# A change to a kernel

A Trainium2 kernel in Tile for eight cores. Each change is traced through the code before it is run; then its result is given, and at the end why.

## The inputs

From the reference program:

~~~python
kernel_name = 'mk_metaformer_d1_conv_nchw768_r4_93a065'
~~~

The reference program's inputs, by name, type and shape, before any split over the cores:

~~~text
x: bfloat16 [8, 192, 16, 16]
L0_conv_Wq: bfloat16 [192, 192]
L0_conv_Wk: bfloat16 [192, 192]
L0_conv_Wv: bfloat16 [192, 192]
L0_conv_Wb: bfloat16 [192, 12]
L0_conv_Wo: bfloat16 [192, 192]
L0_ffn_gate_w: bfloat16 [8, 192]
L0_ffn_gate_b: bfloat16 [8]
L0_ffn_w_fc: bfloat16 [8, 768, 192]
L0_ffn_b_fc: bfloat16 [8, 768]
L0_ffn_w_proj: bfloat16 [8, 192, 768]
L0_ffn_b_proj: bfloat16 [8, 192]
~~~

## The kernel

This version passes the check below.

~~~python
import numpy as np
import ml_dtypes
from concourse import mybir
import concourse.bass as bass
from concourse.libnrt import PhysicalAddress, get_dma_mask_from_physical, logical_to_physical_core_id
F32 = mybir.dt.float32
BF = mybir.dt.bfloat16
I32 = mybir.dt.int32
ACT = mybir.ActivationFunctionType
OP = mybir.AluOpType
AX = mybir.AxisListType
ALL = ("core_a", "core_b", "hbm")
H, D, NB, E, HID, C = 12, 16, 2, 8, 768, 192
GROUPS = [list(range(8))]
def input_shard_spec():
    return {
        "x": (ALL, None, None, None),
        "L0_ffn_w_fc": (ALL, None, None),
        "L0_ffn_w_proj": (ALL, None, None),
    }
def _masks():
    p = np.arange(128)[:, None]
    f = np.arange(128)[None, :]
    q, h = p % 64, np.arange(64)[None, :]
    same = (q // 32) == (h // 32)
    up = -1.0 * (same & (h > q))
    lo = -1.0 * (same & (h < q))
    inc = -1.0 * (same & (h >= q))
    head = -1.0 * ((p // 32) == (h // 16))
    eye = 1.0 * (p == f)
    return np.concatenate([eye, up, lo, inc, head, -head], axis=1).astype(ml_dtypes.bfloat16)
def kernel(tc, ins, outs):
    nc = tc.nc
    V, S, G, T = nc.vector, nc.scalar, nc.gpsimd, nc.tensor
    x_in = ins["x"]
    mask_dram = nc.inline_tensor(_masks())
    with tc.sbuf_pool(name="const", bufs=1) as cp, tc.sbuf_pool(name="work", bufs=2) as wp, \
            tc.psum_pool(name="ps", bufs=4) as pp:
        def bank(b, shape, dt=F32):
            return pp.tile(shape, dt, name=f"ps{b}", tag=f"ps{b}")
        warm = cp.tile([128, 2], F32, name="warm")
        V.memset(warm[:], 1.0)
        S.activation(warm[:, 1:2], warm[:, 0:1], ACT.Sqrt)
        xl = cp.tile([96, 2, 256], BF, name="xl")
        nc.sync.dma_start(out=xl[:], in_=x_in[0].rearrange("(k p) a b -> p k (a b)", p=96))
        mk = cp.tile([128, 448], BF, name="mk")
        nc.scalar.dma_start(out=mk[:], in_=mask_dram[:])
        wqkv = cp.tile([96, 2, 588], BF, name="wqkv")
        for i, (nm, n, eng) in enumerate((("L0_conv_Wk", 192, nc.sync), ("L0_conv_Wv", 192, nc.scalar),
                                          ("L0_conv_Wq", 192, nc.sync), ("L0_conv_Wb", 12, nc.scalar))):
            eng.dma_start(out=wqkv[:, :, 192 * i:192 * i + n], in_=ins[nm][:, :].rearrange("(k p) n -> p k n", p=96))
        wsrc1 = cp.tile([128, 6, C], BF, name="wsrc1")
        nc.sync.dma_start(out=wsrc1[:], in_=ins["L0_ffn_w_fc"][0].rearrange("(m p) c -> p m c", p=128))
        wsrc2 = cp.tile([96, 2, HID], BF, name="wsrc2")
        nc.scalar.dma_start(out=wsrc2[:], in_=ins["L0_ffn_w_proj"][0].rearrange("(k p) h -> p k h", p=96))
        wo = cp.tile([128, 3, C], BF, name="wo")
        V.memset(wo[:], 0.0)
        wo_src = ins["L0_conv_Wo"][:, :].rearrange("(g r e) n -> r e g n", r=4, e=16)
        for r in range(4):
            nc.sync.dma_start(out=wo[32 * r:32 * r + 16], in_=wo_src[r])
        gw = cp.tile([8, C], BF, name="gw")
        nc.sync.dma_start(out=gw[:], in_=ins["L0_ffn_gate_w"][:, :])
        gwT = cp.tile([97, 2, 8], BF, name="gwT")
        nc.sync.dma_start(out=gwT[96:97, 1, :], in_=ins["L0_ffn_gate_b"][:].unsqueeze(0))
        bproj = cp.tile([8, C], BF, name="bproj")
        nc.sync.dma_start(out=bproj[:], in_=ins["L0_ffn_b_proj"][:, :])
        w1T = cp.tile([97, 8, 2, HID], BF, name="w1T")
        nc.sync.dma_start(out=w1T[96:97, :, 1, :], in_=ins["L0_ffn_b_fc"][:, :].unsqueeze(0))
        w2T = cp.tile([128, 8, 6 * C], BF, name="w2T")
        kvr = [cp.tile([128, H, 32], BF, name=f"kv_{b}") for b in range(NB)]
        qpad = [cp.tile([128, H, 32], BF, name=f"qp_{b}") for b in range(NB)]
        for b in range(NB):
            V.memset(qpad[b][:], 0.0)
        sx = cp.tile([128, 8, 3, 4, 32], BF, name="sx")
        V.memset(sx[:], 0.0)
        lm = cp.tile([128, 8, 3, 4, 32], BF, name="lm")
        G.memset(lm[:], 0.0)
        M3s = [cp.tile([128, 4, 3, 128], BF, name=f"M3_{b}") for b in range(NB)]
        for b in range(NB):
            G.memset(M3s[b][:], 0.0)
        fin = [cp.tile([96, 8, 2, 128], BF, name=f"fin{b}") for b in range(NB)]
        for b in range(NB):
            G.memset(fin[b][:], 0.0)
        eye, minc, mhead = mk[:, 0:128], mk[:, 256:320], mk[:, 320:384]
        mpl = mk[:, 128:256].rearrange("p (s f) -> p s f", s=2)
        mpos = mk[:, 384:448].rearrange("p (h d) -> p h d", d=16).unsqueeze(1).broadcast_to([128, 3, 4, 16])
        w1s = cp.tile([96, 2, HID], BF, name="w1s")
        w2s = cp.tile([128, 6, 2, 96], BF, name="w2s")
        def prep_w1():
            for k in range(2):
                t = bank(1, [96, 6, 128], BF)
                for m in range(6):
                    T.transpose(t[:, m, :], wsrc1[:, m, 96 * k:96 * k + 96], eye)
                S.copy(w1s[:, k, :].rearrange("p (m f) -> p m f", m=6), t[:])
        def prep_w2():
            for i in range(2):
                t = bank(1, [128, 3, 2, 96], BF)
                for m in range(3):
                    for k in range(2):
                        T.transpose(t[:, m, k, :], wsrc2[:, k, 128 * (3 * i + m):128 * (3 * i + m) + 128], eye[0:96, 0:96])
                S.copy(w2s[:, 3 * i:3 * i + 3], t[:])
        def rsqrt16(dst, src, tmp):
            V.tensor_scalar(dst.bitcast(I32), src.bitcast(I32), -0.5, 1597463007.0, OP.mult, OP.add)
            for c in (3.0, 12.0):
                V.scalar_tensor_tensor(tmp, dst, src, dst, OP.mult, OP.mult)
                V.scalar_tensor_tensor(dst, tmp, c, dst, OP.subtract, OP.mult)
        def rsqrt(dst, src, tmp):
            V.tensor_scalar(dst.bitcast(I32), src.bitcast(I32), -0.5, 1597463007.0, OP.mult, OP.add)
            for _ in range(2):
                V.tensor_tensor(tmp, dst, dst, OP.mult)
                V.scalar_tensor_tensor(tmp, tmp, -0.5, src, OP.mult, OP.mult)
                V.scalar_tensor_tensor(dst, tmp, 1.5, dst, OP.add, OP.mult)
        ag1 = cp.tile([128, NB, 2], F32, name="ag1")
        eps1 = cp.tile([128, 1], F32, name="eps1")
        V.memset(eps1[:], 1e-6)
        rs1 = cp.tile([128, NB], F32, name="rs1")
        xts, r1, uT = [], [], []
        for b in range(NB):
            xt = bank(b, [128, C], BF)
            for k in range(2):
                T.transpose(xt[:, 96 * k:96 * k + 96], xl[:, k, 128 * b:128 * b + 128], eye[0:96, 0:96])
            st = wp.tile([128, 6], F32, name="st1")
            V.bn_stats(st[:], xt[:])
            V.bn_aggr(ag1[:, b, :], st[:])
            xts.append(xt)
        sd1 = cp.tile([128, NB], F32, name="sd1")
        S.activation(sd1[:], ag1[:, :, 1], ACT.Sqrt, bias=eps1[:])
        S.activation(warm[:, 1:2], sd1[:, 0:1], ACT.Gelu_apprx_tanh)
        V.reciprocal(rs1[:], sd1[:])
        for b in range(NB):
            u = wp.tile([128, C], BF, name="u")
            V.tensor_scalar(u[:], xts[b][:], ag1[:, b, 0:1], rs1[:, b:b + 1], OP.subtract, OP.mult)
            ut = bank(b, [96, 2, 128], BF)
            for k in range(2):
                T.transpose(ut[:, k, :], u[:, 96 * k:96 * k + 96], eye)
            t = cp.tile([96, 2, 128], BF, name=f"uT_{b}")
            V.tensor_copy(t[:], ut[:])
            uT.append(t)
            r = cp.tile([128, C], F32, name=f"r1_{b}")
            V.tensor_tensor(r[:], xts[b][:], u[:], OP.add)
            r1.append(r)
        def project(b):
            pkv = bank(b, [128, 384])
            pqb = bank(b, [128, 204])
            for t, lo, n in ((pkv, 0, 384), (pqb, 384, 204)):
                for k in range(2):
                    T.matmul(t[:], uT[b][:, k, :], wqkv[:, k, lo:lo + n], start=k == 0, stop=k == 1)
            th = wp.tile([128, 588], F32, name="th0")
            z = wp.tile([128, 3, 192], F32, name="z")
            S.activation(th[:, 0:384], pkv[:], ACT.Tanh, scale=0.5)
            S.activation(th[:, 384:588], pqb[:], ACT.Tanh, scale=0.5)
            V.scalar_tensor_tensor(z[:, 0:2].rearrange("p s d -> p (s d)"), th[:, 0:384], 1.0, pkv[:], OP.add, OP.mult)
            V.scalar_tensor_tensor(z[:, 2], th[:, 384:576], 1.0, pqb[:, 0:192], OP.add, OP.mult)
            return th, z
        def bc(t, n):
            return t.unsqueeze(2).broadcast_to([128, n, 16])
        def root(n, name):
            return [wp.tile([128, n], F32, name=f"{name}{i}", bufs=1) for i in range(3)]
        def beta(dst, th):
            V.tensor_scalar(dst, th[:, 576:588], 1.0000001192, 0.5, OP.add, OP.mult)
        def write_kv(b, z, rk, rb, sb, tmp):
            V.scalar_tensor_tensor(tmp[:, 12:24], rb, -1.0, sb, OP.mult, OP.mult)
            V.tensor_tensor(tmp[:, 0:12], tmp[:, 12:24], rk, OP.mult)
            return V.tensor_tensor(kvr[b][:].rearrange("p h (s d) -> p s h d", s=2), z[:, 0:2].rearrange("p s (h d) -> p s h d", d=16),
                                   tmp[:, 0:24].rearrange("p (s h) -> p s h", s=2).unsqueeze(3).broadcast_to([128, 2, 12, 16]), OP.mult)
        def write_q(b, z, rq):
            V.tensor_tensor(qpad[b][:, :, 0:16], z[:, 2].rearrange("p (h d) -> p h d", d=16), bc(rq, 12), OP.mult)
        def spin(n, src, b=1, width=256):
            w = bank(b, [128, width])
            for _ in range(n):
                T.matmul(w[:], src[:, 0:128], src[:, 128:128 + width], start=True, stop=True)
        stt = cp.tile([128, 9, 3, 16], BF, name="stt")
        V.memset(stt[:, 0], 0.0)
        for r in range(4):
            V.tensor_copy(stt[32 * r:32 * r + 32, 0], eye[32 * r:32 * r + 32, 32 * r + 16:32 * r + 32].unsqueeze(1).broadcast_to([32, 3, 16]))
        xfT = cp.tile([97, 2, 256], BF, name="xfT")
        V.memset(xfT[96:97, 1, :], 1.0)
        oT = [cp.tile([96, 2, 128], BF, name=f"oT{b}") for b in range(NB)]
        def in_order(insts):
            for p, q in zip(insts, insts[1:]):
                tc.add_manual_dep(q.ins, p.ins.name, mybir.DependencyInfo(mybir.DependencyClass.NoSync, mybir.DependencyReason.DATA),
                                  reason="row tiles swap banks")
        def swapped(jobs0, jobs1):
            out = []
            for u, v in zip(jobs0, jobs1):
                out += [v(1), u(0)]
            for u, v in zip(jobs0, jobs1):
                out += [v(0), u(1)]
            in_order(out)
            return out[-1]
        last = []
        ots = []
        def turn(b, src, name):
            o = wp.tile([128, 3, 128], BF, name=name)
            t = bank(b, [128, 3, 128], BF)
            for g in range(3):
                m = T.transpose(t[:, g, :], src[:, 4 * g:4 * g + 4, :].rearrange("p h d -> p (h d)"), eye)
                if b:
                    in_order([last[3], m])
            V.tensor_copy(o[:], t[:])
            return o
        def gram(b, kT, oT_, name):
            dst = wp.tile([128, 4, 3, 64], BF, name=name)
            gps = [bank(b, [128, 3, 64]) for _ in range(4)]
            for g in range(3):
                for a in range(2):
                    h = slice(64 * a, 64 * a + 64)
                    for r in range(4):
                        p = slice(32 * r, 32 * r + 16)
                        T.matmul(gps[r][h, g, :], kT[p, g, h], oT_[p, g, h], start=True, stop=True)
            for r in range(4):
                S.copy(dst[:, r], gps[r][:])
            return dst
        def keys(b):
            kT = turn(b, kvr[b], "kT")
            QP = wp.tile([128, 4, 2, 3, 64], BF, name="QP0")
            gsb = gram(b, kT, kT, "gsb")
            for r in range(4):
                V.tensor_tensor(QP[:, r], gsb[:, r].unsqueeze(1).broadcast_to([128, 2, 3, 64]),
                                mpl.unsqueeze(2).broadcast_to([128, 2, 3, 64]), OP.mult)
            return kT, QP
        def queries(b, kT):
            qT = turn(b, qpad[b], "qT")
            GT = wp.tile([128, 4, 3, 64], BF, name="GT")
            gsb2 = gram(b, kT, qT, "gsb2")
            for r in range(4):
                G.tensor_tensor(GT[:, r], gsb2[:, r], minc.unsqueeze(1).broadcast_to([128, 3, 64]), OP.mult)
            return qT, GT
        def square(b, M, lev):
            N = wp.tile([128, 4, 2, 3, 64], BF, name=f"QP{lev}")
            for i in range(2):
                ts = [bank(b, [128, 2, 3, 64]) for _ in range(2)]
                jobs = []
                for j in range(2):
                    def job(a, s, g, j=j):
                        h = slice(64 * a, 64 * a + 64)
                        r = 2 * i + j
                        return T.matmul(ts[j][h, s, g, :], M[h, r, 1 - s, g, :], M[h, r, s, g, :], start=True, stop=True)
                    jobs.append([(lambda a, s=s, g=g, job=job: job(a, s, g)) for s in range(2) for g in range(3)])
                last.append(swapped(*jobs))
                for j in range(2):
                    (V.tensor_copy if b == 0 and j == 1 else S.copy)(N[:, 2 * i + j], ts[j][:])
            return N
        th0, z0 = project(0)
        ss, rn, tmp = root(24, "a")
        sq0 = wp.tile([128, 192], F32, name="sq0", bufs=1)
        first_sq = S.square(sq0[:], z0[:, 0])
        beta(ss[:, 12:24], th0)
        V.tensor_reduce(ss[:, 0:12], sq0[:].rearrange("p (h d) -> p h d", d=16), AX.X, OP.add)
        V.tensor_scalar(ss[:, 0:12], ss[:, 0:12], 4e-6, None, OP.add)
        rsqrt(rn[:], ss[:], tmp[:])
        first_kv = write_kv(0, z0, rn[:, 0:12], rn[:, 12:24], ss[:, 12:24], tmp)
        kT0, QP0 = keys(0)
        with tc.issue_after(first_sq.ins), tc.issue_after(first_kv.ins):
            th1, z1 = project(1)
        ss, rn, tmp = root(48, "b")
        sq1 = wp.tile([128, 3, 192], F32, name="sq1", bufs=1)
        with tc.issue_after(first_sq.ins):
            S.square(sq1[:, 2], z0[:, 2])
        S.square(sq1[:, 0], z1[:, 0])
        S.square(sq1[:, 1], z1[:, 2])
        prep_w1()
        prep_w2()
        with tc.issue_after(first_kv.ins):
            beta(ss[:, 36:48], th1)
            V.tensor_reduce(ss[:, 0:36], sq1[:].rearrange("p s (h d) -> p (s h) d", d=16), AX.X, OP.add)
            V.tensor_scalar(ss[:, 0:36], ss[:, 0:36], 4e-6, None, OP.add)
            rsqrt(rn[:], ss[:], tmp[:])
            write_kv(1, z1, rn[:, 0:12], rn[:, 36:48], ss[:, 36:48], tmp)
            write_q(0, z0, rn[:, 24:36])
            write_q(1, z1, rn[:, 12:24])
        gt = bank(0, [96, 2, 8], BF)
        for k in range(2):
            T.transpose(gt[:, k, :], gw[:, 96 * k:96 * k + 96], eye[0:8, 0:8])
        S.copy(gwT[0:96], gt[:])
        with tc.collective(replica_groups=GROUPS, shared_outs=[w1T[0:96], w2T[:]], sems=2) as cc:
            i1 = cc.remote_dma_broadcast_einops(w1T[0:96], w1s[:], remote_sem=cc.sems[0], repeat="R p k h -> S p R k h")
            i2 = cc.remote_dma_broadcast_einops(w2T[:], w2s[:].rearrange("p m k c -> p (m k c)"), remote_sem=cc.sems[1], repeat="R p f -> S p R f")
            cc.wait_inc(cc.sems[0], i1, acquire=[w1T[0:96]])
            cc.wait_inc(cc.sems[1], i2, acquire=[w2T[:]])
        def delta(b):
            def square_full(M):
                N = M3s[b]
                ts = [bank(b, [128, 2, 3, 64]) for _ in range(2)]
                jobs = []
                for j in range(2):
                    def job(a, r, g, j=j):
                        h = slice(64 * a, 64 * a + 64)
                        return T.matmul(ts[j][h, r, g, :], M[h, 2 * j + r, 1, g, :], M[h, 2 * j + r, 0, g, :], start=True, stop=True)
                    jobs.append([(lambda a, r=r, g=g, job=job: job(a, r, g)) for r in range(2) for g in range(3)])
                last.append(swapped(*jobs))
                for j in range(2):
                    for a in range(2):
                        h = slice(64 * a, 64 * a + 64)
                        (V.tensor_copy if b == 0 and j == 1 and a == 1 else S.copy)(N[h, 2 * j:2 * j + 2, :, h], ts[j][h])
                return N
            def app_full(Yin, M, Yadd, name):
                o = wp.tile([128, H, 32], BF, name=name)
                view = [t[:].rearrange("p (g r) d -> p r g d", r=4) for t in (o, Yadd)]
                for j in range(2):
                    t = bank(b, [128, 2, 3, 32])
                    for r in range(2):
                        for g in range(3):
                            T.matmul(t[:, r, g, :], M[:, 2 * j + r, g, :], Yin[:, 4 * g + 2 * j + r, :], start=True, stop=True)
                    V.tensor_tensor(view[0][:, 2 * j:2 * j + 2], t[:], view[1][:, 2 * j:2 * j + 2], OP.add)
                return o
            def app(Yin, M, Yadd, name):
                o = wp.tile([128, H, 32], BF, name=name)
                view = [t[:].rearrange("p (g r) d -> p r g d", r=4) for t in (o, Yadd)]
                ts = [bank(b, [128, 2, 3, 32]) for _ in range(2)]
                jobs = []
                for j in range(2):
                    def job(a, r, g, j=j):
                        h = slice(64 * a, 64 * a + 64)
                        return T.matmul(ts[j][h, r, g, :], M[h, 2 * j + r, 0, g, :], Yin[h, 4 * g + 2 * j + r, :], start=True, stop=True)
                    jobs.append([(lambda a, r=r, g=g, job=job: job(a, r, g)) for r in range(2) for g in range(3)])
                swapped(*jobs)
                for j in range(2):
                    V.tensor_tensor(view[0][:, 2 * j:2 * j + 2], ts[j][:], view[1][:, 2 * j:2 * j + 2], OP.add)
                return o
            kT, QP = (kT0, QP0) if b == 0 else keys(b)
            Y = kvr[b]
            M1 = square(b, QP, 1)
            Y1 = app(Y, QP, Y, "Y1")
            qT, GT = queries(b, kT)
            M2 = square(b, M1, 2)
            Y2 = app(Y1, M1, Y1, "Y2")
            M3 = square_full(M2)
            Y3 = app(Y2, M2, Y2, "Y3")
            Ya = app_full(Y3, M3, Y3, "Ya")
            Yb = app_full(Ya, M3, Y3, "Yb")
            Yf = app_full(Yb, M3, Y3, "Yf")
            lps = [bank(b, [128, 3, 64]) for _ in range(4)]
            for g in range(3):
                for c in range(4):
                    p = slice(32 * c, 32 * c + 32)
                    T.matmul(lps[c][:, g, :].rearrange("p (h d) -> p h d", d=16), Yf[p, 4 * g:4 * g + 4, :].rearrange("p r d -> p (r d)"), kvr[b][p, 4 * g:4 * g + 4, 0:16], start=True, stop=True)
            def operator(c):
                V.tensor_tensor(lm[:, 4 * b + c, :, :, 0:16], lps[c][:].rearrange("p g (h d) -> p g h d", d=16),
                                mhead.rearrange("p (h d) -> p h d", d=16).unsqueeze(1).broadcast_to([128, 3, 4, 16]), OP.mult)
            qo = wp.tile([128, 3, 128], BF, name="qo")
            ot = wp.tile([128, 3, 128], BF, name="ot")
            def expand(i):
                V.tensor_tensor(sx[:, i, :, :, 0:16], stt[:, i].unsqueeze(2).broadcast_to([128, 3, 4, 16]), mpos, OP.mult)
            def out(c0, c1):
                op_ = bank(b, [128, 3, 32 * (c1 - c0)])
                for g in range(3):
                    for c in range(c0, c1):
                        T.matmul(op_[:, g, 32 * (c - c0):32 * (c - c0) + 32], sx[:, 4 * b + c, g].rearrange("p a d -> p (a d)"),
                                 qo[:, g, 32 * c:32 * c + 32], start=True, stop=True)
                S.mul(ot[:, :, 32 * c0:32 * c1], op_[:], -0.5)
            operator(0)
            expand(4 * b)
            qop = []
            for c in range(3):
                i = 4 * b + c
                sp = bank(b, [128, 3, 16])
                for g in range(3):
                    T.matmul(sp[:, g, :], lm[:, i, g].rearrange("p a d -> p (a d)"), stt[:, i, g, :], start=True, stop=True)
                V.tensor_tensor(stt[:, i + 1], sp[:], stt[:, i], OP.add)
                if c < 2 or b == 0:
                    operator(c + 1)
                expand(i + 1)
                if c < 2:
                    qop.append(bank(b, [128, 3, 64]))
                    h = slice(64 * c, 64 * c + 64)
                    for g in range(3):
                        for r in range(4):
                            T.matmul(qop[c][32 * r:32 * r + 32, g, :], Yf[h, 4 * g + r, :], GT[h, r, g, :], start=True, stop=True)
                    t = slice(64 * c, 64 * c + 64)
                    V.tensor_tensor(qo[:, :, t], qop[c][:], qT[:, :, t], OP.add)
            out(0, 3)
            out(3, 4)
            if b == 0:
                sp = bank(b, [128, 3, 16])
                for g in range(3):
                    T.matmul(sp[:, g, :], lm[:, 3, g].rearrange("p a d -> p (a d)"), stt[:, 3, g, :], start=True, stop=True)
                V.tensor_tensor(stt[:, 4], sp[:], stt[:, 3], OP.add)
            ots.append(ot)
            yp = bank(b, [128, C])
            for g in range(3):
                T.matmul(yp[:], ot[:, g, :], wo[:, g, :], start=g == 0, stop=g == 2)
            x1 = wp.tile([128, C], F32, name="x1")
            V.tensor_tensor(x1[:], yp[:], r1[b][:], OP.add)
            return x1
        def gate(b, x1):
            tok = slice(128 * b, 128 * b + 128)
            st = wp.tile([128, 6], F32, name="st")
            ag = wp.tile([128, 2], F32, name="ag")
            sm = wp.tile([128, 3], F32, name="sm")
            xf = wp.tile([128, C], BF, name="xf")
            V.bn_stats(st[:], x1[:])
            V.bn_aggr(ag[:], st[:])
            V.tensor_scalar(sm[:, 0:1], ag[:, 1:2], 1e-5, None, OP.add)
            rsqrt16(sm[:, 1:2], sm[:, 0:1], sm[:, 2:3])
            V.tensor_scalar(xf[:], x1[:], ag[:, 0:1], sm[:, 1:2], OP.subtract, OP.mult)
            ft = bank(b, [96, 2, 128], BF)
            for k in range(2):
                T.transpose(ft[:, k, :], xf[:, 96 * k:96 * k + 96], eye)
            V.tensor_scalar(xfT[0:96, :, tok], ft[:], 0.0625, None, OP.mult)
            sc = bank(b, [128, 8])
            T.matmul(sc[:], xfT[0:96, 0, tok], gwT[0:96, 0, :], start=True, stop=False)
            T.matmul(sc[:], xfT[:, 1, tok], gwT[:, 1, :], start=False, stop=True)
            scs = wp.tile([128, 8], F32, name="scs")
            m8 = wp.tile([128, 8], F32, name="m8")
            nb_ = wp.tile([128, 1], F32, name="nb")
            th = wp.tile([128, 8], F32, name="th")
            msk = wp.tile([128, 8], F32, name="msk")
            comb = wp.tile([128, 8], F32, name="comb")
            combb = wp.tile([128, 8], BF, name="combb")
            V.tensor_copy(scs[:], sc[:])
            V.max(m8[:], scs[:])
            V.tensor_scalar(nb_[:], m8[:, 0:1], m8[:, 1:2], -0.5, OP.add, OP.mult)
            S.activation(th[:], scs[:], ACT.Tanh, bias=nb_[:])
            V.tensor_scalar(msk[:], scs[:], m8[:, 1:2], 0.5, OP.is_ge, OP.mult)
            V.scalar_tensor_tensor(comb[:], th[:], 1.0, msk[:], OP.add, OP.mult)
            V.tensor_copy(combb[:], comb[:])
            return comb, combb
        def bias(b, acc, combb):
            ctp = bank(b, [8, 128], BF)
            T.transpose(ctp[:], combb[:], eye)
            combT = wp.tile([8, 128], BF, name="combT")
            V.tensor_copy(combT[:], ctp[:])
            bp = bank(b, [128, C])
            T.matmul(bp[:], combT[:], bproj[:], start=True, stop=True)
            V.tensor_tensor(acc[:], bp[:], acc[:], OP.add)
        def experts(b, x1, comb, combb):
            tok = slice(128 * b, 128 * b + 128)
            hT = wp.tile([128, 48, 128], BF, name="hT")
            accb = wp.tile([128, C], BF, name="accb")
            def fc(q):
                f = bank(b, [128, 4, 128])
                for j in range(4):
                    e, mm = divmod(4 * q + j, 6)
                    T.matmul(f[:, j, :], w1T[0:96, e, 0, 128 * mm:128 * mm + 128], xfT[0:96, 0, tok], start=True, stop=False)
                    T.matmul(f[:, j, :], w1T[:, e, 1, 128 * mm:128 * mm + 128], xfT[:, 1, tok], start=False, stop=True)
                S.activation(hT[:, 4 * q:4 * q + 4, :], f[:], ACT.Gelu_apprx_tanh)
            def proj(e, acc):
                p2 = bank(b, [128, C])
                for m in range(6):
                    T.matmul(p2[:], hT[:, 6 * e + m, :], w2T[:, e, C * m:C * m + C], start=m == 0, stop=m == 5)
                V.scalar_tensor_tensor(accb[:] if e == 7 else acc[:], p2[:], comb[:, e:e + 1], acc[:], OP.mult, OP.add)
            for q in range(12):
                fc(q)
                if q % 3 == 2 and q > 2:
                    proj(2 * (q // 3) - 2, x1)
                    proj(2 * (q // 3) - 1, x1)
                if q == 8:
                    bias(b, x1, combb)
            proj(6, x1)
            proj(7, x1)
            ft = bank(b, [96, 2, 128], BF)
            for k in range(2):
                T.transpose(ft[:, k, :], accb[:, 96 * k:96 * k + 96], eye)
            V.tensor_copy(oT[b][:], ft[:])
        x1s, gates = [], []
        for b in range(NB):
            x1s.append(delta(b))
            if b == 0:
                with tc.high_priority(offset=-5000):
                    spin(18, ots[0][:].rearrange("p g t -> p (g t)"), 0, 128)
            gates.append(gate(b, x1s[b]))
        with tc.collective(replica_groups=GROUPS, shared_outs=[fin[0][:], fin[1][:]], sems=2) as cc:
            for b in range(NB):
                experts(b, x1s[b], *gates[b])
                for arm in tc.SwitchCoreId([mybir.EngineType.Pool], n=128):
                    base = arm.logical - arm.logical % 8
                    dst = logical_to_physical_core_id(base)
                    pa = PhysicalAddress.from_phys(dst)
                    r = arm.logical % 8
                    cc.remote_dma(fin[b][:, r], oT[b][:], remote_sem=cc.sems[b], pid=pa.pnc, routing_id=pa.rid,
                                  dma_engine_mask=get_dma_mask_from_physical(arm.pa.phys, dst))
                    if r == 0:
                        tot = sum(bin(get_dma_mask_from_physical(logical_to_physical_core_id(base + q), dst)).count("1") for q in range(8))
                        cc.wait_inc(cc.sems[b], tot, acquire=[fin[b][:]])
                o = outs[0][:, :, 8 * b:8 * b + 8, :].rearrange("b (k p) y z -> p b k (y z)", p=96)
                nc.sync.dma_start(out=o, in_=fin[b][:])
~~~

## The check

Each version is built for the chip and then run in the instruction-level simulator with its race detector on. The run must end, and the outputs must be finite and agree with the reference within bounds. A version can fail by a data race, a semaphore race, a deadlock, NaN or inf, wrong values, a read of memory that it has not written, or a refusal by the build. The simulator fills memory that was never written with NaN and refuses most reads of bytes that still belong to an earlier tile. Tile gives a tile its slot at its first write; tiles of one tag take their slots in the order in which the code first writes them, while other ready work may be reordered; a deadlock over slots is found when the kernel is built. The race detector takes semaphore waits and drains, with what follows from them, as order. Queue order serves between TensorE's matmuls and transposes, except in the row-tile case below; on another engine it does not order a compute instruction's write after an earlier compute instruction's read, whatever the distance. It also counts as data races, when nothing orders them, two engines on one PSUM bank and 32-partition quadrant, reads included; two matmuls from different row tiles of one tiling mode into one bank and quadrant; and two Pool instructions in which different Q7 cores both read or both write the same 16 partitions, the cores being counted from each operand's start partition. A wait on an engine's compute instruction covers its earlier compute instructions. Most reads of SBUF or PSUM bytes last written under another tensor's name are refused, padding included.

## Change 1, to the kernel above

~~~diff
--- before.py
+++ after.py
@@ -104,7 +104,7 @@
             for c in (3.0, 12.0):
                 V.scalar_tensor_tensor(tmp, dst, src, dst, OP.mult, OP.mult)
                 V.scalar_tensor_tensor(dst, tmp, c, dst, OP.subtract, OP.mult)
-        def rsqrt(dst, src, tmp):
+        def rsqrt(dst, src, tmp, V=V):
             V.tensor_scalar(dst.bitcast(I32), src.bitcast(I32), -0.5, 1597463007.0, OP.mult, OP.add)
             for _ in range(2):
                 V.tensor_tensor(tmp, dst, dst, OP.mult)
@@ -156,14 +156,14 @@
             return t.unsqueeze(2).broadcast_to([128, n, 16])
         def root(n, name):
             return [wp.tile([128, n], F32, name=f"{name}{i}", bufs=1) for i in range(3)]
-        def beta(dst, th):
+        def beta(dst, th, V=V):
             V.tensor_scalar(dst, th[:, 576:588], 1.0000001192, 0.5, OP.add, OP.mult)
-        def write_kv(b, z, rk, rb, sb, tmp):
+        def write_kv(b, z, rk, rb, sb, tmp, V=V):
             V.scalar_tensor_tensor(tmp[:, 12:24], rb, -1.0, sb, OP.mult, OP.mult)
             V.tensor_tensor(tmp[:, 0:12], tmp[:, 12:24], rk, OP.mult)
             return V.tensor_tensor(kvr[b][:].rearrange("p h (s d) -> p s h d", s=2), z[:, 0:2].rearrange("p s (h d) -> p s h d", d=16),
                                    tmp[:, 0:24].rearrange("p (s h) -> p s h", s=2).unsqueeze(3).broadcast_to([128, 2, 12, 16]), OP.mult)
-        def write_q(b, z, rq):
+        def write_q(b, z, rq, V=V):
             V.tensor_tensor(qpad[b][:, :, 0:16], z[:, 2].rearrange("p (h d) -> p h d", d=16), bc(rq, 12), OP.mult)
         def spin(n, src, b=1, width=256):
             w = bank(b, [128, width])
@@ -261,14 +261,16 @@
         S.square(sq1[:, 1], z1[:, 2])
         prep_w1()
         prep_w2()
+        spin(10, w1s[:, 0, :])
+        spin(8, w2s[:].rearrange("p m k c -> p (m k c)"))
         with tc.issue_after(first_kv.ins):
-            beta(ss[:, 36:48], th1)
+            beta(ss[:, 36:48], th1, G)
             V.tensor_reduce(ss[:, 0:36], sq1[:].rearrange("p s (h d) -> p (s h) d", d=16), AX.X, OP.add)
-            V.tensor_scalar(ss[:, 0:36], ss[:, 0:36], 4e-6, None, OP.add)
-            rsqrt(rn[:], ss[:], tmp[:])
-            write_kv(1, z1, rn[:, 0:12], rn[:, 36:48], ss[:, 36:48], tmp)
-            write_q(0, z0, rn[:, 24:36])
-            write_q(1, z1, rn[:, 12:24])
+            G.tensor_scalar(ss[:, 0:36], ss[:, 0:36], 4e-6, None, OP.add)
+            rsqrt(rn[:], ss[:], tmp[:], G)
+            write_kv(1, z1, rn[:, 0:12], rn[:, 36:48], ss[:, 36:48], tmp, G)
+            write_q(0, z0, rn[:, 24:36], G)
+            write_q(1, z1, rn[:, 12:24], G)
         gt = bank(0, [96, 2, 8], BF)
         for k in range(2):
             T.transpose(gt[:, k, :], gw[:, 96 * k:96 * k + 96], eye[0:8, 0:8])
@@ -322,9 +324,9 @@
             Y = kvr[b]
             M1 = square(b, QP, 1)
             Y1 = app(Y, QP, Y, "Y1")
-            qT, GT = queries(b, kT)
             M2 = square(b, M1, 2)
             Y2 = app(Y1, M1, Y1, "Y2")
+            qT, GT = queries(b, kT)
             M3 = square_full(M2)
             Y3 = app(Y2, M2, Y2, "Y3")
             Ya = app_full(Y3, M3, Y3, "Ya")
~~~

### Trace

1. The diff, hunk by hunk.
 - `rsqrt(dst, src, tmp, V=V)`: the engine becomes a parameter.
 - `beta`, `write_kv`, `write_q`: the same parameter, placed last.
 - `spin(10, w1s[:, 0, :])` and `spin(8, w2s...)`: two new tiles of tag `ps1`, [128, 256] F32, written by 10 and 8 matmuls.
 - The block for `th1`: `beta`, the epsilon add, `rsqrt`, `write_kv(1)` and both `write_q` calls go to GpSimd. `V.tensor_reduce` stays on VectorE. Buffers: `ss`, `rn`, `tmp` of `root(48, "b")`, `z0`, `z1`, `kvr[1]`, `qpad[0]`, `qpad[1]`.
 - `delta`: `queries(b, kT)` moves from after `Y1` to after `Y2`. Tag `ps{b}`, tiles `qT`, `GT`, `gsb2`.

2. Do the defaults and argument positions bind correctly? `V, S, G, T = ...` is assigned at the top of `kernel`, so `V=V` is evaluated when each helper is defined. `rsqrt(rn[:], ss[:], tmp[:], G)` fills the fourth parameter, `beta(ss[:, 36:48], th1, G)` the third, `write_kv(1, z1, rk, rb, sb, tmp, G)` the seventh and `write_q(0, z0, rn[:, 24:36], G)` the fourth. Batch 0's calls omit the argument and stay on VectorE, so `first_kv` is still a VectorE instruction.

3. Does any moved operand lie in PSUM, which GpSimd cannot touch according to the Trainium skill's page on PSUM? `th1` is `wp.tile([128, 588], F32)`; `z` is `wp.tile([128, 3, 192])`; `ss`, `rn`, `tmp` come from `wp` in `root`; `kvr` and `qpad` come from `cp`. The PSUM reads of `pkv` and `pqb` are inside `project`, whose S and V calls are untouched. All moved operands are SBUF.

4. Are the moved shapes and operations sound on GpSimd? `write_kv` gives a [128, 2, 12, 16] output, with an input of the same shape and a zero-step broadcast: one partition dim plus three free dims. `write_q` has [128, 12, 16]. `tmp[:, 0:24]` has both halves written by the two lines above it, and `tmp` is 48 wide, so slices fit. `scalar_tensor_tensor` on GpSimd is new here: the Trainium skill does not say whether that form is refused there. `G.tensor_tensor` is already used for `GT`, but that does not cover this form; a small refusal risk stays open.

5. Does the bit trick change value on GpSimd? `V.tensor_scalar(dst.bitcast(I32), src.bitcast(I32), -0.5, 1597463007.0, OP.mult, OP.add)` uses ordinary elementwise arithmetic. The Trainium skill's GPSIMD page says the ordinary elementwise path computes in fp32, the exact integer case being a `TENSOR_TENSOR` add. So the seed is an fp32 result converted to int32, with an error around 64 to 128 units in a mantissa of 2^23. Two Newton rounds follow, `tmp = dst*dst; tmp = -0.5*tmp*src; dst = (tmp+1.5)*dst`, and absorb a seed error of that size and any difference in rounding.

6. Is `ss` fully written before `rsqrt` reads `ss[:]`? Columns 36:48 come from `beta`; columns 0:36 come from the VectorE reduce, then the GpSimd add of 4e-6 in place. That covers 48 of 48. The reduce's inputs `sq1` planes 0, 1 and 2 are written by the three `S.square` lines. The reduce to the epsilon add is a cross-engine read-after-write on tracked tiles, for which Tile issues the wait.

7. Can two Q7 cores meet on 16 partitions, or a later Pool instruction read stale data? Each moved operand starts at partition 0 and covers 128 partitions, so core k touches 16k to 16k+15 in every one of them. In `rsqrt` each of seven instructions reads its predecessor's output on the same core's partitions. The write-after-read pairs, for example `dst` read by the square and then rewritten, are on one tile and tracked. The older `G.memset` calls also start at partition 0, and `GT` likewise. This closes.

8. Does losing `issue_after(first_kv.ins)` on the moved operations expose a race? The context adds NoSync edges only for instructions on `first_kv`'s engine, so GpSimd gets none. The edge only shaped the order of issue. Data needs are separate: `write_q(0)` writes `qpad[0][:, :, 0:16]` after the `V.memset`, tracked across engines; `z0` is only read. `write_kv(1)` touches `kvr[1]`, whereas `first_kv` wrote `kvr[0]`. The two `root` sets have names `a0..a2` and `b0..b2`, hence separate tags. No order of correctness is lost.

9. Do the spins read written bytes and fit? `w1s[:, 0, :]` is [96, 768]; `src[:, 0:128]` and `src[:, 128:384]` read columns 0 to 383, written by `S.copy(w1s[:, 0, :]...)` in `prep_w1`. `w2s` flattens to [128, 1152]; columns 0 to 383 are m = 0 and 1, written by the i = 0 copy covering m = 0 to 2. The output is 256 fp32, 1 KiB of a 2 KiB bank. Every matmul starts and stops its own group, so no accumulation is stale. The broadcasts also only read `w1s` and `w2s`.

10. Can the spin tiles deadlock the slots? Tag `ps1` has four. In code order its tiles are `xt`, `ut`, `pkv`, `pqb`, two from `prep_w1`, two from `prep_w2`, then two spins. Each earlier tile is freed by readers placed earlier in the code: the residual add, the `V.tensor_copy` of `ut`, tanh and z, and the S copies. A spin tile has only TensorE accessors and frees after its last matmul. The next `ps1` user is `turn(1, ...)`, after `delta(0)`. No awaited instruction lies later than its waiter.

11. Could an unread spin tile leave a row-tile conflict when its slot is reused? Without a reader, the successor on a spin's slot follows that spin's matmuls. Spins use K = 96 and K = 128, both in the full-height mode. Successors in `ps1` are `turn`'s K = 128 transpose and then `gram`'s tiles, whose K = 16 rows are another tiling mode; the counted conflict needs different row tiles of one mode. Within a spin all matmuls share one row position. So this closes too.

12. Does moving `queries` disturb `last` or the banks? Only `square` and `square_full` append. For b = 0 the two levels give `last[0..3]` and `square_full` gives `last[4]`. `turn` indexes `last[3]` only if b is 1, by which time it exists. The added edge points from a batch 1 transpose to an older batch 0 matmul, so no cycle arises.

13. Are `qT` and `GT` still written before their readers, and do `ps0` slots turn over? Outside `queries` itself, the readers are `qop` and the `qo` add inside the state loop, well after `Y3` and `Yf`. The moved call requests one `turn` tile and four `gram` tiles. Before it come two `app` tiles, read by the `Y2` adds; after it come two `square_full` tiles, needing `gsb2` copies that depend only on earlier matmuls. The `gram` reuse of a slot follows a reader that waited for its matmuls, so row tiles 0, 32, 64 and 96 do not meet. `M2` is held in `QP2` of two buffers and is unaffected.

14. Weighing: no unordered access, unwritten byte or slot cycle was found. The riskiest new access is GpSimd's in-place chain on `ss`, `rn` and `tmp` after VectorE's reduce; it closes because these are tracked tiles with every operand starting at partition 0. The remaining doubt is the builder's acceptance of `scalar_tensor_tensor` on GpSimd, against which no printed line speaks. The forecast is a pass.

Verdict before the run: it passes the check (chance of passing: 80 in 100).

### Result

The version was refused by the build.

~~~text
ValueError: I-353: Engine Pool is invalid for TensorScalarPtr instruction. Must be DVE. A scalar_tensor_tensor runs only on the Vector engine (DVE), and the compiler refuses the program. Use nc.vector.scalar_tensor_tensor
~~~

## Trying a fix

Steps 4 and 14 left this open. I-353 names a scalar_tensor_tensor on Pool, which the compiler accepts only on DVE. The change passes G into rsqrt and write_kv. The first such call in code order is the -0.5 product in rsqrt; its 1.5 line follows, so two rounds make four calls, and the first line of write_kv makes a fifth. The tensor_scalar calls that precede them are another form. A repair that keeps these calls on GpSimd has to give it the same arithmetic without the fused form. A helper serves all five calls: on G it does a tensor_scalar into the scratch, then a tensor_tensor. Each scratch is either the output or tmp, whose old value is dead afterwards. Other engines keep the fused call, so the first `rsqrt` call and `first_kv` stay as they were.

~~~diff
--- before.py
+++ after.py
@@ -105,10 +105,15 @@
                 V.scalar_tensor_tensor(tmp, dst, src, dst, OP.mult, OP.mult)
                 V.scalar_tensor_tensor(dst, tmp, c, dst, OP.subtract, OP.mult)
+        def scaled(eng, dst, src, c, other, op, scratch):
+            if eng is G:
+                eng.tensor_scalar(scratch, src, c, None, op)
+                return eng.tensor_tensor(dst, scratch, other, OP.mult)
+            return eng.scalar_tensor_tensor(dst, src, c, other, op, OP.mult)
         def rsqrt(dst, src, tmp, V=V):
             V.tensor_scalar(dst.bitcast(I32), src.bitcast(I32), -0.5, 1597463007.0, OP.mult, OP.add)
             for _ in range(2):
                 V.tensor_tensor(tmp, dst, dst, OP.mult)
-                V.scalar_tensor_tensor(tmp, tmp, -0.5, src, OP.mult, OP.mult)
-                V.scalar_tensor_tensor(dst, tmp, 1.5, dst, OP.add, OP.mult)
+                scaled(V, tmp, tmp, -0.5, src, OP.mult, tmp)
+                scaled(V, dst, tmp, 1.5, dst, OP.add, tmp)
         ag1 = cp.tile([128, NB, 2], F32, name="ag1")
         eps1 = cp.tile([128, 1], F32, name="eps1")
@@ -160,5 +165,5 @@
             V.tensor_scalar(dst, th[:, 576:588], 1.0000001192, 0.5, OP.add, OP.mult)
         def write_kv(b, z, rk, rb, sb, tmp, V=V):
-            V.scalar_tensor_tensor(tmp[:, 12:24], rb, -1.0, sb, OP.mult, OP.mult)
+            scaled(V, tmp[:, 12:24], rb, -1.0, sb, OP.mult, tmp[:, 12:24])
             V.tensor_tensor(tmp[:, 0:12], tmp[:, 12:24], rk, OP.mult)
             return V.tensor_tensor(kvr[b][:].rearrange("p h (s d) -> p s h d", s=2), z[:, 0:2].rearrange("p s (h d) -> p s h d", d=16),
~~~

No scalar_tensor_tensor reaches Pool any more: five fused calls become ten plain ones on the same fp32 tiles, from partition 0 and over 128 partitions. No tile is added, and the products keep their order. The open risks are a later refusal that I-353 hid, the integer seed's conversion on Pool, and an ordering fault from the spins or the moved queries call. None shows in the code, so a pass is likely. Chance of passing: 80 in 100.

The patched version passed the check.

The run confirms that the build accepts the split form and that the values, with the integer seed on Pool, stay within bounds; the patched version was not run on a chip. The patch cures the fault. It keeps every moved call on Pool and gives up only the fusion there, ten instructions for five. The two hunks were not tested separately. `rsqrt16` keeps its fused calls on `V`, so nothing else needs mending.

## Why change 1 failed

The rule comes from the message: the fused form exists for the Vector engine alone, and the build refuses it on any version that issues it from Pool.

Before the change the same lines stood in `rsqrt` and `write_kv`, protected because `V` was always `nc.vector`. The other moved forms, `tensor_scalar` and `tensor_tensor`, are accepted on Pool, as the passing run shows.

On a chip. The build refuses this version, so no program exists and nothing reaches a chip.

The trace in hindsight. Step 4 met the deciding point and let it go: "`scalar_tensor_tensor` on GpSimd is new here", with "a small refusal risk". It took the operation as probably allowed because nothing forbade it, and step 14 turned that into "against which no printed line speaks".

The printed code gave a warning. In the passing kernel every `scalar_tensor_tensor` is on `V`, while the compute lines on `G` are only `memset` and one plain `tensor_tensor`, with no fused form. The Trainium skill's VectorE page names `scalar_tensor_tensor` among that engine's instructions. The printed text thus supports strong doubt, not proof.

Step 4 also did not count the uses, any one of which is enough. Step 2 says that batch 0's calls omit the argument, which is false for `write_q(0, z0, rn[:, 24:36], G)`: that call moves to GpSimd, though it did not cause the refusal. Step 3 tested only the memory of the operands, not whether the instruction exists on the engine. Step 5's argument about the seed could not matter until the build accepted the program; the patched version keeps that seed on Pool, and its values pass.

To carry over. When a helper's engine becomes a parameter and GpSimd is passed in, list every instruction form in the helper's body and check each for that engine; `scalar_tensor_tensor` is refused on Pool.
